# A change to a kernel

A Trainium2 kernel in raw Bass. Each change is traced through the code before it is run; then its result is given, and at the end why.

## The inputs

From the reference program:

~~~python
kernel_name = 'mk_hybrid_d2_jaxref_r8_2f9783'
~~~

The reference program's inputs, by name, type and shape:

~~~text
L0_attn_a_x: float32 [4, 512, 128]
L0_attn_a_w_qkv: float32 [128, 384]
L0_attn_a_w_proj: float32 [128, 128]
L0_attn_a_q_gamma: float32 [8]
L0_attn_a_q_beta: float32 [8]
L0_attn_a_k_gamma: float32 [8]
L0_attn_a_k_beta: float32 [8]
L0_attn_b_W_dq: float32 [128, 32]
L0_attn_b_W_uq: float32 [32, 128]
L0_attn_b_W_dkv: float32 [128, 32]
L0_attn_b_W_uk: float32 [32, 128]
L0_attn_b_W_uv: float32 [32, 128]
L0_attn_b_W_o: float32 [128, 128]
L0_ffn_Wqkv: float32 [6, 128, 3072]
L0_ffn_q_scale: float32 [6, 64]
L0_ffn_k_scale: float32 [6, 64]
L0_ffn_Wo: float32 [6, 1024, 128]
L0_ffn_ln_g: float32 [6, 128]
L0_ffn_ln_b: float32 [6, 128]
L0_ffn_W1: float32 [6, 128, 682]
L0_ffn_b1: float32 [6, 682]
L0_ffn_W2: float32 [6, 341, 128]
L0_ffn_b2: float32 [6, 128]
L1_attn_a_w_qkv: float32 [128, 384]
L1_attn_a_proj_matrix: float32 [16, 8, 32]
L1_attn_a_w_out: float32 [128, 128]
L1_attn_a_b_out: float32 [128]
L1_attn_b_w_qkv: float32 [3, 16, 8, 128]
L1_attn_b_w_o: float32 [128, 128]
L1_ffn_w_gate: int32 [384, 128]
L1_ffn_w_up: int32 [384, 128]
L1_ffn_w_down: int32 [128, 384]
~~~

## The kernel

This version passes the check below. Parts that the changes do not touch are left out, as marked.

~~~python
import numpy as np
from contextlib import ExitStack
import concourse.bass as bass
from concourse import mybir
from concourse.alu_op_type import AluOpType as ALU
F32 = mybir.dt.float32
BF16 = mybir.dt.bfloat16
I32 = mybir.dt.int32
ACT = mybir.ActivationFunctionType
AX = mybir.AxisListType
P = 128
BATCH, SEQ = 4, 512
TOK = BATCH * SEQ
EPS = 1e-5
DEPTH, HEADS, HD, WIN = 6, 16, 64, 32
INNER = HEADS * HD
QKV = 3 * INNER
FF = int(P * 4 * 2 / 3)
FF_ROWS = [min(P, FF - P * j) for j in range(3)]
UNITS = 4
TB = SEQ // P
SLOTS = UNITS * TB
KEYS = WIN + P
NEG = -1e30
SH, SD = 16, 8
SG = SH // 4
FF_LOADS = 12
NORM_SCALE = 2.0 ** 16
AHEAD = 80
class Events:
    def __init__(self, ctx, nc, name):
        self.sem = ctx.enter_context(nc.semaphore(name))
        self.start = 0
    def at(self, n):
        return n + self.start
    def past(self, n):
        self.start += n
class Counts:
    def __init__(self, eng, turn, per_turn):
        self.eng, self.turn, self.per_turn, self.bases, self.ahead = eng, turn, per_turn, {}, 0
    def next(self):
        after = Counts(self.eng, self.turn, self.per_turn)
        after.bases, after.ahead = self.bases, self.ahead + 1
        return after
    def wait(self, e, n):
        k = self.per_turn[e]
        if k not in self.bases:
            base = self.turn * k
            self.bases[k] = base if isinstance(base, int) else self.eng.snap(base)
        self.eng.wait_ge(e.sem, self.bases[k] + (e.start + n + self.ahead * k))
# ... lines 51 to 84 left out
class Core:
    def __init__(self, nc, ctx, d):
        self.nc, self.ctx, self.d = nc, ctx, d
        self.names = 0
        sb = self.sb
        self.x = sb(ctx, "x", [P, TOK])
        self.z = sb(ctx, "z", [P, TOK])
        self.ident = sb(ctx, "ident", [P, P])
        self.ident16 = sb(ctx, "ident16", [P, P], BF16)
        self.mean_w = sb(ctx, "mean_w", [P, P])
        self.small = sb(ctx, "small", [P, 8])
        self.ps = ctx.enter_context(nc.psum_tensor("ps", [P, 8, 512], F32))
        self.ev = {}
    def sb(self, ctx, name, shape, dt=F32):
        self.names += 1
        return ctx.enter_context(self.nc.sbuf_tensor(f"{name}_{self.names}", shape, dt))
    def events(self, *names):
        for n in names:
            if n not in self.ev:
                self.ev[n] = Events(self.ctx, self.nc, n)
        got = [self.ev[n] for n in names]
        return got[0] if len(got) == 1 else got
EPS_COL, LN_UP_COL = 0, 1
# ... lines 108 to 114 left out
        def _(sp):
            sp.dma_start(core.ident[:, :], d["identity"]).then_inc(loaded_id.sem, 16)
            sp.dma_start(xt[:, :, :], d["L0_attn_a_x"].rearrange("b (t p) c -> p (b t) c", p=P)).then_inc(loaded.sem, 16)
        @block.gpsimd
        def _(pool):
            pool.memset(core.mean_w[:, :], 1.0 / P).then_inc(made.sem, 1)
            pool.memset(core.small[:, EPS_COL:EPS_COL + 1], EPS).then_inc(made.sem, 1)
            pool.memset(core.small[:, LN_UP_COL:LN_UP_COL + 1], float(8.0 * np.log(2.0))).then_inc(made.sem, 1)
        @block.tensor
        def _(pe):
            pe.wait_ge(loaded_id.sem, 16)
            pe.wait_ge(loaded.sem, 16)
            for k in range(TOK // P):
                bank = k // 4 % 4
                last = pe.transpose(core.ps[:, bank, k % 4 * P:k % 4 * P + P], xt[:, k, :], core.ident[:, :])
                if k % 4 == 3:
                    last.then_inc(turned.sem, 1)
        @block.vector
        def _(dve):
            dve.wait_ge(loaded_id.sem, 16)
            dve.tensor_copy(core.ident16[:, :], core.ident[:, :])
            for b in range(BATCH):
                dve.wait_ge(turned.sem, b + 1)
                dve.tensor_copy(core.x[:, b * SEQ:(b + 1) * SEQ], core.ps[:, b, :]).then_inc(moved.sem, 1)
# ... lines 139 to 145 left out
        def _(pe):
            for k in range(TOK // P):
                last = pe.transpose(core.ps[:, k // 4, k % 4 * P:k % 4 * P + P], core.x[:, k * P:k * P + P], core.ident[:, :])
                if k % 4 == 3:
                    last.then_inc(turned.sem, 1)
        @block.vector
        def _(dve):
            for b in range(BATCH):
                dve.wait_ge(turned.sem, b + 1)
                dve.tensor_copy(yt[:, b * TB:b * TB + TB, :], core.ps[:, b, :].rearrange("p (t c) -> p t c", t=TB)).then_inc(moved.sem, 1)
        @block.sync
        def _(sp):
            for b in range(BATCH):
                sp.wait_ge(moved.sem, b + 1)
                sp.dma_start(d["out"][b].rearrange("(t p) c -> p t c", p=P), yt[:, b * TB:b * TB + TB, :]).then_inc(stored.sem, 16)
            sp.wait_ge(stored.sem, 16 * BATCH)
def normalise(core, add_z):
# ... lines 163 to 172 left out
        def _(pe):
            for b in range(BATCH):
                if add_z:
                    pe.wait_ge(added.sem, added.at(b + 1))
                pe.matmul(ps[:, b, :], core.mean_w[:, :], x[:, cols[b]], start=True, stop=True).then_inc(mean.sem, 1)
            for b in range(BATCH):
                pe.wait_ge(squared.sem, squared.at(b + 1))
                pe.matmul(ps[:, 4 + b, :], core.mean_w[:, :], q[:, cols[b]], start=True, stop=True).then_inc(var.sem, 1)
        @block.vector
        def _(dve):
            if add_z:
                for b in range(BATCH):
                    dve.tensor_tensor(x[:, cols[b]], x[:, cols[b]], z[:, cols[b]], ALU.add).then_inc(added.sem, 1)
            for b in range(BATCH):
                if add_z:
                    dve.wait_ge(added.sem, added.at(b + 1))
                dve.wait_ge(mean.sem, mean.at(b + 1))
                dve.tensor_tensor(c[:, cols[b]], x[:, cols[b]], ps[:, b, :], ALU.subtract).then_inc(centred.sem, 1)
            for b in range(BATCH):
                dve.wait_ge(rstd.sem, rstd.at(b + 1))
                dve.tensor_tensor(z[:, cols[b]], c[:, cols[b]], r[:, cols[b]], ALU.mult).then_inc(done.sem, 1)
        @block.scalar
        def _(act):
            act.preload_act_table_set("natural_log_exp_and_others")
            for b in range(BATCH):
                act.wait_ge(centred.sem, centred.at(b + 1))
                act.activation(q[:, cols[b]], c[:, cols[b]], ACT.Square).then_inc(squared.sem, 1)
            for b in range(BATCH):
                act.wait_ge(var.sem, var.at(b + 1))
                act.activation(r[:, cols[b]], ps[:, 4 + b, :], ACT.Ln, bias=core.small[:, EPS_COL:EPS_COL + 1]).then_inc(ln.sem, 1)
            for b in range(BATCH):
                act.wait_ge(ln.sem, ln.at(b + 1))
                act.activation(r[:, cols[b]], r[:, cols[b]], ACT.Exp, scale=-0.5).then_inc(rstd.sem, 1)
    if add_z:
        added.past(BATCH)
    for e in (mean, centred, squared, var, ln, rstd, done):
        e.past(BATCH)
def add_z_to_x(core):
    nc, x, z = core.nc, core.x, core.z
    with nc.Block() as block:
        @block.vector
        def _(dve):
            dve.tensor_tensor(x[:, :], x[:, :], z[:, :], ALU.add)
def local_block(core):
    nc, d, x, z, ps = core.nc, core.d, core.x, core.z, core.ps
    ev = core.events
    qk_ready, v_ready, tr_ready, s_ready, pt_ready, pbt_ready, av_ready, wo_ready, ff_mm = ev(
        "qk_ready", "v_ready", "tr_ready", "s_ready", "pt_ready", "pbt_ready", "av_ready", "wo_ready", "ff_mm")
    sq_done, v_kept, q_kept, exp_done, ln_done, inv_done, o_kept, ff_act = ev(
        "sq_done", "v_kept", "q_kept", "exp_done", "ln_done", "inv_done", "o_kept", "ff_act")
    rope_done, ss_done, ssc_done, k_kept, max_done, recip_done, pt_kept, pbt_kept, z_added, ff_dve, tables_done, xs_done, fs_done, shift_done = ev(
        "rope_done", "ss_done", "ssc_done", "k_kept", "max_done", "recip_done", "pt_kept", "pbt_kept", "z_added", "ff_dve", "tables_done", "xs_done", "fs_done", "shift_done")
    sum_done, qkr_done, pn_done, cleared = ev("sum_done", "qkr_done", "pn_done", "cleared")
    ld_wq, ld_scales, ld_wo, ld_ff, ld_tables = ev("ld_wq", "ld_scales", "ld_wo", "ld_ff", "ld_tables")
    per_slot = [qk_ready, tr_ready, s_ready, pt_ready, av_ready, sq_done, q_kept, ln_done, inv_done,
                rope_done, ss_done, ssc_done, k_kept, max_done, recip_done, pt_kept, sum_done, qkr_done, pn_done]
    per_turn = {exp_done: 2 * SLOTS, v_ready: 3 * UNITS, v_kept: 3 * UNITS, pbt_ready: UNITS, wo_ready: UNITS, o_kept: UNITS,
                pbt_kept: UNITS, z_added: UNITS, ff_mm: 9, ff_act: 7, ff_dve: 6, xs_done: 1, fs_done: 1}
    for e in per_slot:
        per_turn[e] = SLOTS
# ... lines 233 to 241 left out
    for e in owner:
        e.past(AHEAD)
    TURN_SLOTS = SLOTS + 2
    CLEARED = 7 + 11
    LAG_TR, LAG_KEEP, LAG_S, LAG_PT, LAG_AV = 1, 2, 3, 4, 5
    O_GROUP = {9: 0, 13: 1, 17: 2, 4: -1}
    WO_GROUP = {11: 0, 15: 1, 3: -2, 7: -1}
    behind = {s_ready: 1, max_done: 1, exp_done: 2, recip_done: 1, pn_done: 2, pt_ready: 2, pt_kept: 3,
              av_ready: 3, pbt_ready: 1, pbt_kept: 1, o_kept: 1, wo_ready: 2, z_added: 2}
    def item(s, lag, whole, rest=True):
        k = s - lag
        if 0 <= k < SLOTS:
            return k if whole else None
        if rest and k < 0 and k + TURN_SLOTS < SLOTS:
            return k + TURN_SLOTS - SLOTS
        return None
    PJ0, PJ1, TR0, TR1, SS, PO = ps[:, 0, :], ps[:, 1, :], ps[:, 2, :], ps[:, 3, :], (4, 5), (6, 7)
    def start_ahead(eng, who):
        for e, w in owner.items():
            if w == who:
                eng.sem_inc(e.sem, AHEAD - (behind[e] if e in behind else 0))
    def Turn(eng, l, b):
        return Counts(eng, l * BATCH + b, per_turn)
    def ff_weights(eng, turn):
        eng.wait_ge(ld_ff.sem, (turn.turn + (BATCH - 2)) // BATCH * (16 * FF_LOADS) + (ld_ff.start + 16))
    with ExitStack() as ctx:
# ... lines 268 to 310 left out
        def _(sp):
# ... lines 312 to 315 left out
            with sp.Fori(0, DEPTH) as l:
# ... lines 317 to 322 left out
                for s, name in enumerate(("L0_ffn_q_scale", "L0_ffn_k_scale")):
                    row = d[name][bass.ds(l, 1), :]
                    for e in range(2):
                        half = row[:, e * 32:e * 32 + 32].to_broadcast([P, 32])
                        sp.dma_start(scales[:, 0, s, e, :], half).then_inc(ld_scales.sem, 16)
                        sp.dma_start(scales[:, 1, s, 1 - e, :], half).then_inc(ld_scales.sem, 16)
# ... lines 329 to 394 left out
                def made(e, n):
                    turn.wait(e, n if whole else 0 if stats else -per_turn[e])
# ... lines 397 to 538 left out
        def _(act):
# ... lines 540 to 618 left out
            slot(turn, TURN_SLOTS - 1, False, False)
        def shifted(dve, to, at, row, sem):
            col = row * SEQ
            dve.tensor_scalar(to[0:64, at:at + SEQ], z[0:64, bass.ds(col, SEQ)], 1.0, None, ALU.mult)
            dve.tensor_scalar(to[64:P, at + 1:at + SEQ], z[64:P, bass.ds(col, SEQ - 1)], 1.0, None, ALU.mult).then_inc(sem, 1)
        def tails(dve):
            dve.tensor_copy(xtail[:, :, :], xs[:, WIN:].rearrange("p (t c) -> p t c", t=TB)[:, :, P - WIN:]).then_inc(xs_done.sem, 1)
        @block.vector
        def _(dve):
# ... lines 628 to 638 left out
            def slot(turn, s, whole, stats, b, before, two_before):
# ... lines 640 to 677 left out
                if s in WO_GROUP and (whole or WO_GROUP[s] < 0):
                    gg = WO_GROUP[s]
                    turn.wait(z_added, gg)
                    turn.wait(wo_ready, gg + 1)
                    row = bass.ds(before if gg < 0 else b * SEQ, SEQ)
                    dve.tensor_tensor(z[:, row], z[:, row], PJ1, ALU.add).then_inc(z_added.sem, 1)
                if whole and s < SLOTS:
                    turn.wait(inv_done, s - 1)
# ... lines 686 to 702 left out
                if s == TURN_SLOTS - 1:
# ... lines 704 to 708 left out
                    turn.wait(ff_mm, 9)
                    row = bass.ds(two_before, SEQ)
                    dve.scalar_tensor_tensor(z[:, row], PJ1, ffc[:, 2:3], z[:, row], ALU.add, ALU.add).then_inc(ff_dve.sem, 1)
            with dve.Fori(0, DEPTH) as l:
                dve.wait_ge(ld_scales.sem, l * 128 + (ld_scales.start + 128))
# ... lines 714 to 733 left out
    for e, k in per_turn.items():
        e.past(turns * k + (k if e in (xs_done, fs_done) else 2 * k if e in (ff_mm, ff_act, ff_dve) else 0))
    shift_done.past(1 + turns)
    tables_done.past(3 + 2 * DEPTH)
    cleared.past(CLEARED)
    ld_wq.past(16 + 16 * DEPTH)
    ld_scales.past(128 * DEPTH)
    ld_wo.past(16 * DEPTH)
    ld_ff.past(16 + 16 * FF_LOADS * DEPTH)
    ld_tables.past(64)
def swiglu(core, first):
    nc, d, x, z, ps = core.nc, core.d, core.x, core.z, core.ps
    ld_w, floated, scaled, turned, kept = core.events("sw_ld", "sw_floated", "sw_scaled", "sw_turned", "sw_kept")
    gate_mm, up_mm, y_mm, silu_done, h_done, added = core.events("sw_gate", "sw_up", "sw_y", "sw_silu", "sw_h", "sw_added")
    T = 3
    per_turn = {gate_mm: T, up_mm: T, silu_done: T, h_done: T, y_mm: 1, added: 1}
# ... lines 750 to 758 left out
            def _(sp):
                sp.dma_start(wi[:, 0, :, :], d["L1_ffn_w_gate"].rearrange("(t p) c -> p t c", p=P)).then_inc(ld_w.sem, 16)
                sp.dma_start(wi[:, 1, :, :], d["L1_ffn_w_up"].rearrange("(t p) c -> p t c", p=P)).then_inc(ld_w.sem, 16)
                sp.dma_start(wi[:, 2, :, :], d["L1_ffn_w_down"].rearrange("p (t c) -> p t c", c=P)).then_inc(ld_w.sem, 16)
            @block.vector
            def _(dve):
                dve.wait_ge(ld_w.sem, 48)
                dve.tensor_copy(wf[:, :, :, :], wi[:, :, :, :]).then_inc(floated.sem, 1)
                dve.wait_ge(floated.sem, 1)
                dve.tensor_scalar(wf[:, :, :, :], wf[:, :, :, :], float(np.float32(1.0 / 127.0)), None, ALU.mult).then_inc(scaled.sem, 1)
                for k in range(3):
                    dve.wait_ge(turned.sem, k + 1)
                    dve.tensor_copy(w[:, k, :, :], ps[:, k, 0:T * P].rearrange("p (t c) -> p t c", t=T)).then_inc(kept.sem, 1)
            @block.tensor
            def _(pe):
                pe.wait_ge(scaled.sem, 1)
                for k in range(3):
                    for t in range(T):
                        last = pe.transpose(ps[:, k, t * P:t * P + P], wf[:, k, t, :], core.ident[:, :])
                    last.then_inc(turned.sem, 1)
    for e in per_turn:
        e.past(AHEAD)
    with ExitStack() as ctx:
        sg = core.sb(ctx, "sg", [P, T, SEQ])
        sh = core.sb(ctx, "sh", [P, T, SEQ])
        block = ctx.enter_context(nc.Block())
        @block.tensor
        def _(pe):
            for e in (gate_mm, up_mm, y_mm):
                pe.sem_inc(e.sem, AHEAD)
            with pe.Fori(0, BATCH) as b:
                turn = Counts(pe, b, per_turn)
                zb = z[:, bass.ds(b * SEQ, SEQ)]
                for t in range(T):
                    turn.wait(silu_done, t + 1 - T)
                    pe.matmul(ps[:, t, :], w[:, 0, t, :], zb, start=True, stop=True).then_inc(gate_mm.sem, 1)
                    turn.wait(h_done, t + 1 - T)
                    pe.matmul(ps[:, T + t, :], w[:, 1, t, :], zb, start=True, stop=True).then_inc(up_mm.sem, 1)
                turn.wait(added, 0)
                for t in range(T):
                    turn.wait(h_done, t + 1)
                    last = pe.matmul(ps[:, 2 * T, :], w[:, 2, t, :], sh[:, t, :], start=t == 0, stop=t == T - 1)
                last.then_inc(y_mm.sem, 1)
        @block.scalar
        def _(act):
            act.sem_inc(silu_done.sem, AHEAD)
            act.preload_act_table(ACT.Silu)
            with act.Fori(0, BATCH) as b:
                turn = Counts(act, b, per_turn)
                for t in range(T):
                    turn.wait(gate_mm, t + 1)
                    turn.wait(h_done, t + 1 - T)
                    act.activation(sg[:, t, :], ps[:, t, :], ACT.Silu).then_inc(silu_done.sem, 1)
        @block.vector
        def _(dve):
            dve.sem_inc(h_done.sem, AHEAD)
            dve.sem_inc(added.sem, AHEAD)
            with dve.Fori(0, BATCH) as b:
                turn = Counts(dve, b, per_turn)
                for t in range(T):
                    turn.wait(y_mm, 0)
                    turn.wait(up_mm, t + 1)
                    turn.wait(silu_done, t + 1)
                    dve.tensor_tensor(sh[:, t, :], sg[:, t, :], ps[:, T + t, :], ALU.mult).then_inc(h_done.sem, 1)
                turn.wait(y_mm, 1)
                xb = x[:, bass.ds(b * SEQ, SEQ)]
                dve.tensor_tensor(xb, xb, ps[:, 2 * T, :], ALU.add).then_inc(added.sem, 1)
    for e, k in per_turn.items():
        e.past(BATCH * k)
PARTS = 3
STACK = PARTS * PARTS * SD
M_ROW = 96
def load_output_weights(core, sp, wp, w, sem):
    rows = w.rearrange("(g j c) m -> j c g m", g=SG, j=4)
    for j in range(4):
        sp.dma_start(wp[32 * j:32 * j + SD, :, :], rows[j]).then_inc(sem, 16)
def small_attention(core, kind):
    nc, d, x, z, ps = core.nc, core.d, core.x, core.z, core.ps
    causal = kind != "norm"
    ev = core.events
    scale = float(SD) ** -0.5
    n = "L0_attn_a" if kind == "norm" else "L0_attn_b" if kind == "latent" else "L1_attn_b"
    if causal:
        q_pieces = [[(3, 0)], [(0, 0), (2, P)], [(1, 0)]]
        k_pieces = [[(0, 0)], [(1, 0), (3, 3 * P)], [(2, 0)]]
        part = {j: (off, SEQ - P * j) for j, off in enumerate((0, 512, 1024, 896))}
    else:
        q_pieces = [[(i, 0)] for i in range(TB)]
        k_pieces = [[(j, 0)] for j in range(TB)]
        part = {j: (512 * j, SEQ) for j in range(TB)}
    width = 1280 if causal else 2048
    NP = len(q_pieces)
    Q_BANKS, K_BANKS, AV_BANK, MISC_BANK = (0, 1, 2), (3, 4, 5), 6, 7
    LAG = 7
    RING = 8 if causal else 6
    V_BANK = 1 if kind == "latent" else 2
    STEPS = SH + LAG + 2
    ld_w, prep_dve, prep_pe, prep_pool = ev("sa_ld_w", "sa_prep_dve", "sa_prep_pe", "sa_prep_pool")
    proj_mm, s_mm, mt_mm, st_mm, av_mm, sum_mm, y_mm = ev(
        "sa_proj_mm", "sa_s_mm", "sa_mt_mm", "sa_st_mm", "sa_av_mm", "sa_sum_mm", "sa_y_mm")
    proj_act, exp_done, out_kept, ln_done, recip_done = ev(
        "sa_proj_act", "sa_exp_done", "sa_out_kept", "sa_ln_done", "sa_recip_done")
    v_early = ev("sa_v_early")
    row_kept, v_kept, qk_normed, cut_done, max_done, mcut_done, out_normed, added = ev(
        "sa_row_kept", "sa_v_kept", "sa_qk_normed", "sa_cut_done", "sa_max_done", "sa_mcut_done", "sa_out_normed", "sa_added")
    ld_stack, ld_m = ev("sa_ld_stack", "sa_ld_m")
    n_mm = {"norm": 4, "latent": 2, "plain": 1}[kind]
    n_act = {"norm": 5, "latent": 2, "plain": 1}[kind]
    owner = {
        "pe": {proj_mm: n_mm, s_mm: NP * SH, mt_mm: SG, st_mm: NP * SH, av_mm: SG, sum_mm: SG, y_mm: 1},
        "act": {proj_act: n_act, exp_done: NP * SH, out_kept: SG, ln_done: SG, recip_done: SG},
        "dve": {row_kept: 1, v_early: 1, v_kept: 1, qk_normed: 1, cut_done: 5, max_done: NP * SH, mcut_done: 6 * SG, out_normed: SG, added: 1},
    }
    if kind != "norm":
        del owner["dve"][qk_normed]
    per_turn = {e: k for es in owner.values() for e, k in es.items()}
    for e in per_turn:
        e.past(AHEAD)
    loads = 2 * PARTS * PARTS
    LOOK_BACK = 2 * 16 * PARTS
    for e in (ld_stack, ld_m):
        e.past(LOOK_BACK)
    per_turn[ld_stack] = 16 * loads
    per_turn[ld_m] = 16 * PARTS * SG
    with ExitStack() as ctx:
        sb = lambda *a: core.sb(ctx, *a)
        w = sb("w", [P, 3, P])
        wp = sb("wp", [P, SG, P])
        gb = sb("gb", [P, 4])
        sums = sb("sums", [P, P])
        mean8 = sb("mean8", [P, P])
        cmask = sb("cmask", [P, P], BF16)
        qs = sb("qs", [P, 2, SH, SEQ], BF16)
        ks = sb("ks", [P, 2, SH, SEQ], BF16)
        vt = sb("vt", [P, SEQ])
        va = sb("va", [P, TB, SH, 32])
        hb = sb("hb", [P, SEQ])
        xf = sb("xf", [P, 2, SEQ])
        x1 = sb("x1", [P, 2, SEQ])
        cut = sb("cut", [P, PARTS, 2, SEQ], BF16)
        nm = sb("nm", [P, SH, TB])
        mf = sb("mf", [4 * TB, P])
        m1 = sb("m1", [4 * TB, P])
        mcut = sb("mcut", [4 * TB, 2, PARTS, P], BF16)
        pt = sb("pt", [P, RING, width])
        ou = sb("ou", [P, 2, SEQ])
        rr = sb("rr", [P, 2, SEQ])
        on = sb("on", [P, SG, SEQ])
        with ExitStack() as prep:
            tmp = core.sb(prep, "tmp", [P, 4, P])
            mean = core.sb(prep, "mean", [P, 2, SH])
            block = prep.enter_context(nc.Block())
            @block.gpsimd
            def _(pool):
                pool.memset(wp[:, :, :], 0.0).then_inc(prep_pool.sem, 1)
                pool.memset(va[:, :, :, :], 0.0).then_inc(prep_pool.sem, 1)
                pool.memset(qs[:, :, :, :], 0.0).then_inc(prep_pool.sem, 1)
                pool.memset(ks[:, :, :, :], 1.0).then_inc(prep_pool.sem, 1)
                pool.memset(tmp[:, 3, :], 0.0).then_inc(prep_pool.sem, 1)
                pool.wait_ge(prep_pool.sem, prep_pool.at(5))
                pool.memset(va[:, :, :, SD:SD + 1], 1.0).then_inc(prep_pool.sem, 1)
            @block.sync
            def _(sp):
                sp.dma_start(sums[:, :], d["sum_rows"]).then_inc(ld_w.sem, 16)
                if kind == "norm":
                    sp.dma_start(mean8[:, :], d["mean_of_8"]).then_inc(ld_w.sem, 16)
                    sp.dma_start(tmp[:, 0:3, :], d[f"{n}_w_qkv"].rearrange("p (s c) -> p s c", s=3)).then_inc(ld_w.sem, 16)
                    for col, name in enumerate(("q_gamma", "q_beta", "k_gamma", "k_beta")):
                        for c in range(SD):
                            sp.dma_start(gb[SH * c:SH * c + SH, col:col + 1], d[f"{n}_{name}"][c:c + 1].rearrange("(a c) -> a c", a=1).to_broadcast([SH, 1])).then_inc(ld_w.sem, 16)
                elif kind == "latent":
                    sp.dma_start(tmp[:, 0, :], d["causal"]).then_inc(ld_w.sem, 16)
                    sp.dma_start(w[:, 0, 0:32], d[f"{n}_W_dq"]).then_inc(ld_w.sem, 16)
                    sp.dma_start(w[:, 0, 32:64], d[f"{n}_W_dkv"]).then_inc(ld_w.sem, 16)
                    sp.dma_start(tmp[0:32, 1, :], d[f"{n}_W_uq"]).then_inc(ld_w.sem, 16)
                    sp.dma_start(tmp[0:32, 2, :], d[f"{n}_W_uk"]).then_inc(ld_w.sem, 16)
                    sp.dma_start(mean8[0:32, :], d[f"{n}_W_uv"]).then_inc(ld_w.sem, 16)
                else:
                    sp.dma_start(mean8[:, :], d["causal"]).then_inc(ld_w.sem, 16)
                    sp.dma_start(tmp[:, 0:3, :], d[f"{n}_w_qkv"].rearrange("s h c m -> (h c) s m")).then_inc(ld_w.sem, 16)
                    sp.dma_start(rr[:, 0, 0:P], d[f"{n}_w_o"]).then_inc(ld_w.sem, 16)
                sp.wait_ge(prep_pool.sem, prep_pool.at(1))
                if kind != "plain":
                    load_output_weights(core, sp, wp, d[f"{n}_w_proj" if kind == "norm" else f"{n}_W_o"], ld_w.sem)
            by_channel = lambda a: a.rearrange("p s (c h) -> p s h c", h=SH)
            n_ld = {"norm": 3 + 4 * SD + 4, "latent": 7 + 4, "plain": 4}[kind]
            @block.vector
            def _(dve):
                dve.wait_ge(ld_w.sem, ld_w.at(16 * n_ld))
                if kind == "norm":
                    heads = tmp[:, 0:2, :].rearrange("p s (h c) -> p s h c", c=SD)
                    dve.tensor_reduce(mean[:, :, :], heads, AX.X, ALU.add).then_inc(prep_dve.sem, 1)
                    dve.wait_ge(prep_dve.sem, prep_dve.at(1))
                    dve.tensor_scalar(mean[:, :, :], mean[:, :, :], 1.0 / SD, None, ALU.mult).then_inc(prep_dve.sem, 1)
                    dve.wait_ge(prep_dve.sem, prep_dve.at(2))
                    dve.tensor_tensor(by_channel(w[:, 0:2, :]), heads, mean[:, :, :, None].to_broadcast([P, 2, SH, SD]), ALU.subtract).then_inc(prep_dve.sem, 1)
                    dve.tensor_copy(w[:, 2, :], tmp[:, 2, :])
                    dve.tensor_scalar(gb[:, 0:2], gb[:, 0:2], scale, None, ALU.mult).then_inc(prep_dve.sem, 1)
                elif kind == "latent":
                    dve.tensor_copy(by_channel(w[0:32, 1:3, :]), tmp[0:32, 1:3, :].rearrange("p s (h c) -> p s h c", c=SD))
                    dve.tensor_copy(cmask[:, :], tmp[:, 0, :]).then_inc(prep_dve.sem, 1)
                else:
                    dve.tensor_copy(cmask[:, :], mean8[:, :]).then_inc(prep_dve.sem, 1)
                    dve.wait_ge(prep_pool.sem, prep_pool.at(5))
                    for g in range(SG):
                        if g:
                            dve.wait_ge(prep_pe.sem, prep_pe.at(1 + g))
                        dve.tensor_copy(tmp[:, 3, :].rearrange("p (j c) -> p j c", j=4)[:, :, 0:SD],
                                        rr[:, 0, g * 32:g * 32 + 32].rearrange("p (j c) -> p j c", j=4)).then_inc(prep_dve.sem, 1)
                    dve.wait_ge(prep_pe.sem, prep_pe.at(5))
                    dve.tensor_copy(by_channel(w[:, 0:2, :]), ps[:, 0, 0:2 * P].rearrange("p (s h c) -> p s h c", s=2, c=SD))
                    dve.tensor_copy(w[:, 2, :], ps[:, 0, 2 * P:3 * P])
                    dve.tensor_copy(wp[:, :, :], ps[:, 1, :].rearrange("p (g c) -> p g c", g=SG)).then_inc(prep_dve.sem, 1)
            if kind == "plain":
                @block.tensor
                def _(pe):
                    pe.wait_ge(ld_w.sem, ld_w.at(16 * n_ld))
                    for s in range(3):
                        last = pe.transpose(ps[:, 0, s * P:s * P + P], tmp[:, s, :], core.ident[:, :])
                    last.then_inc(prep_pe.sem, 1)
                    for g in range(SG):
                        pe.wait_ge(prep_dve.sem, prep_dve.at(2 + g))
                        pe.transpose(ps[:, 1, g * P:g * P + P], tmp[:, 3, :], core.ident[:, :]).then_inc(prep_pe.sem, 1)
            ld_w.past(16 * n_ld)
            prep_dve.past({"norm": 4, "latent": 1, "plain": 6}[kind])
            prep_pe.past(5 if kind == "plain" else 0)
            prep_pool.past(6)
        block = ctx.enter_context(nc.Block())
        def sums_by(k):
            return len([kk for kk in range(k) if kk - LAG >= 5 and (kk - LAG) % 4 == 1])
        def sum_of(pe, turn, gg, k):
            turn.wait(out_kept, gg + 1)
            turn.wait(mcut_done, 6 * min(k // 4, SG) - 5)
            turn.wait(ln_done, gg)
            pe.matmul(ps[:, MISC_BANK, :], sums[:, :], ou[:, gg % 2, :], start=True, stop=True).then_inc(sum_mm.sem, 1)
        @block.sync
        def _(sp):
            def stacks(nxt, row):
                nxt.wait(cut_done, 5)
                nxt.wait(st_mm, -NP * SH)
                for c in range(PARTS * PARTS):
                    rows = slice(SD * c, SD * c + SD)
                    for to, s, p in ((qs, 0, c // PARTS), (ks, 1, c % PARTS)):
                        sp.dma_start(to[rows, row % 2, :, :], cut[:, p, s, :]).then_inc(ld_stack.sem, 16)
            def maxima(turn, row):
                for g in range(SG):
                    turn.wait(mcut_done, 6 * g + 6)
                    for c in range(PARTS):
                        sp.dma_start(qs[M_ROW + c:M_ROW + c + 1, row % 2, 4 * g:4 * g + 4, :].rearrange("o h (i t) -> o (h i) t", i=TB), mcut[:, g % 2, c, :]).then_inc(ld_m.sem, 16)
            for e in (ld_stack, ld_m):
                sp.sem_inc(e.sem, LOOK_BACK)
            stacks(Counts(sp, 0, per_turn), 0)
            for b in range(BATCH - 1):
                turn = Counts(sp, b, per_turn)
                maxima(turn, b)
                stacks(turn.next(), b + 1)
            maxima(Counts(sp, BATCH - 1, per_turn), BATCH - 1)
        @block.tensor
        def _(pe):
            for e in owner["pe"]:
                pe.sem_inc(e.sem, AHEAD)
            def prepare(nxt, step):
                if step == 0:
                    nxt.wait(max_done, 0)
                    nxt.wait(row_kept, 1)
                    if kind == "latent":
                        pe.matmul(ps[0:32, 0, :], w[:, 0, 0:32], hb[:, :], start=True, stop=True)
                        pe.matmul(ps[0:32, 1, :], w[:, 0, 32:64], hb[:, :], start=True, stop=True).then_inc(proj_mm.sem, 1)
                    else:
                        for s in range(2):
                            last = pe.matmul(ps[:, s, :], w[:, s, :], hb[:, :], start=True, stop=True)
                        if kind == "norm":
                            last.then_inc(proj_mm.sem, 1)
                        else:
                            values(hb, w[:, 2, :])
                if step == 1 and kind == "latent":
                    nxt.wait(proj_act, 1)
                    pe.matmul(ps[:, 2, :], w[0:32, 1, :], xf[0:32, 0, :], start=True, stop=True)
                    pe.matmul(ps[:, 0, :], w[0:32, 2, :], xf[0:32, 1, :], start=True, stop=True)
                    values(xf[0:32, 1, :], mean8[0:32, :])
                if step in (1, 2) and kind == "norm":
                    nxt.wait(proj_act, step)
                    pe.matmul(ps[:, 2, :], mean8[:, :], x1[:, step - 1, :], start=True, stop=True).then_inc(proj_mm.sem, 1)
                if step == 3 and kind == "norm":
                    nxt.wait(proj_act, 3)
                    values(hb, w[:, 2, :])
            def values(rows, weights):
                for t in range(TB):
                    last = pe.matmul(ps[:, V_BANK, t * P:t * P + P], rows[:, t * P:t * P + P], weights, start=True, stop=True)
                last.then_inc(proj_mm.sem, 1)
            def row(turn, nxt, b):
                qsr = qs[:, b % 2, :, :]
                ksr = ks[:, b % 2, :, :]
                turn.wait(v_early, 1)
                turn.wait(ld_stack, 16 * loads)
                for k in range(STEPS):
                    if k < SH:
                        for n_, piece in enumerate(q_pieces):
                            n = NP * k + n_
                            turn.wait(max_done, max(n - 2, 0))
                            bank = ps[:, Q_BANKS[n % 3], :]
                            for i, col in piece:
                                keys = P * (i + 1) if causal else SEQ
                                if causal:
                                    pe.matmul(bank[:, col + i * P:col + i * P + P], core.ident16[:, :], cmask[:, :], start=True, stop=False, skip_group_check=True)
                                last = pe.matmul(bank[:, col:col + keys], qsr[0:STACK, k, i * P:i * P + P], ksr[0:STACK, k, 0:keys],
                                                 start=not causal, stop=True, skip_group_check=True)
                            last.then_inc(s_mm.sem, 1)
                    if k % 4 == 0 and 0 < k <= SH:
                        g = k // 4 - 1
                        turn.wait(max_done, NP * k)
                        if g == 0:
                            turn.wait(added, 0)
                        turn.wait(ln_done, sums_by(k))
                        pe.matmul(ps[0:4 * TB, MISC_BANK, 0:P], nm[:, 4 * g:4 * g + 4, :].rearrange("p h i -> p (h i)"), core.ident[:, :], start=True, stop=True).then_inc(mt_mm.sem, 1)
                    h = k - LAG
                    if 0 <= h < SH:
                        if h % 4 == 0:
                            turn.wait(ld_m, 16 * PARTS * (h // 4 + 1))
                        for n_, piece in enumerate(k_pieces):
                            n = NP * h + n_
                            turn.wait(exp_done, max(n - 2, 0))
                            bank = ps[:, K_BANKS[n % 3], :]
                            for j, col in piece:
                                q0 = P * j if causal else 0
                                cols = part[j][1]
                                if causal:
                                    pe.matmul(bank[:, col:col + P], cmask[:, :], core.ident16[:, :], start=True, stop=False, skip_group_check=True)
                                last = pe.matmul(bank[:, col:col + cols], ksr[0:M_ROW + PARTS, h, j * P:j * P + P],
                                                 qsr[0:M_ROW + PARTS, h, q0:SEQ], start=not causal, stop=True, skip_group_check=True)
                            last.then_inc(st_mm.sem, 1)
                    if h >= 4 and h % 4 == 0:
                        gg = h // 4 - 1
                        turn.wait(exp_done, 4 * NP * (gg + 1))
                        turn.wait(out_kept, gg)
                        turn.wait(v_kept, 1)
                        for j in range(TB):
                            off, cols = part[j]
                            for hh in range(4):
                                last = pe.matmul(ps[32 * hh:32 * hh + 32, AV_BANK, SEQ - cols:SEQ], va[:, j, 4 * gg + hh, :],
                                                 pt[:, (4 * gg + hh) % RING, off:off + cols], start=j == 0, stop=j == TB - 1, skip_group_check=True)
                        last.then_inc(av_mm.sem, 1)
                    if h >= 5 and h % 4 == 1:
                        sum_of(pe, turn, h // 4 - 1, k)
                    if nxt is not None and k > SH:
                        prepare(nxt, k - SH - 1)
                turn.wait(out_normed, SG)
                turn.wait(ln_done, SG)
                for gg in range(SG):
                    last = pe.matmul(ps[:, MISC_BANK, :], wp[:, gg, :], on[:, gg, :], start=gg == 0, stop=gg == SG - 1)
                last.then_inc(y_mm.sem, 1)
            first = Counts(pe, 0, per_turn)
            for step in range(4):
                prepare(first, step)
            for b in range(BATCH - 1):
                turn = Counts(pe, b, per_turn)
                row(turn, turn.next(), b)
            row(Counts(pe, BATCH - 1, per_turn), None, BATCH - 1)
        @block.scalar
        def _(act):
            for e in owner["act"]:
                act.sem_inc(e.sem, AHEAD)
            act.preload_act_table_set("natural_log_exp_and_others")
            def keep_out(turn, gg):
                turn.wait(av_mm, gg + 1)
                turn.wait(out_normed, gg - 1)
                act.activation(ou[:, gg % 2, :], ps[:, AV_BANK, :], ACT.Copy).then_inc(out_kept.sem, 1)
            def over_sum(turn, gg):
                turn.wait(sum_mm, gg + 1)
                act.activation(rr[:, gg % 2, :], ps[:, MISC_BANK, :], ACT.Ln).then_inc(ln_done.sem, 1)
                turn.wait(ln_done, gg + 1)
                act.activation(rr[:, gg % 2, :], rr[:, gg % 2, :], ACT.Exp, scale=-1.0).then_inc(recip_done.sem, 1)
            def prepare(nxt, step):
                if kind == "norm":
                    if step == 0:
                        nxt.wait(proj_mm, 1)
                        nxt.wait(cut_done, 0)
# ... lines 1136 to 1151 left out
                if kind != "norm" and step == 1:
# ... lines 1153 to 1156 left out
                    act.activation(xf[:, 1, :], ps[:, k_bank, :], ACT.Copy).then_inc(proj_act.sem, 1)
            def row(turn, nxt):
                for h in range(SH + 2):
                    if h < SH:
# ... lines 1161 to 1172 left out
                    if h >= 5 and h % 4 == 1:
                        over_sum(turn, h // 4 - 1)
                    if nxt is not None and 10 <= h < 14:
                        prepare(nxt, h - 10)
            first = Counts(act, 0, per_turn)
            for step in range(4):
                prepare(first, step)
            for b in range(BATCH - 1):
                turn = Counts(act, b, per_turn)
                row(turn, turn.next())
            row(Counts(act, BATCH - 1, per_turn), None)
        @block.vector
        def _(dve):
            for e in owner["dve"]:
                dve.sem_inc(e.sem, AHEAD)
            def keep_row(nxt, b):
                nxt.wait(proj_mm, 0)
                dve.tensor_scalar(hb[:, :], z[:, bass.ds(b * SEQ, SEQ)], 1.0, None, ALU.mult).then_inc(row_kept.sem, 1)
            def prepare(nxt):
                if kind == "norm":
                    nxt.wait(proj_act, 4)
                    dve.tensor_tensor(x1[:, :, :], ps[:, 0:2, :], xf[:, :, :], ALU.mult).then_inc(qk_normed.sem, 1)
                nxt.wait(proj_mm, n_mm)
                nxt.wait(v_kept, 0)
                if kind == "plain":
                    nxt.wait(proj_act, 1)
                dve.tensor_copy(vt[:, :], ps[:, V_BANK, :]).then_inc(v_early.sem, 1)
                nxt.wait(proj_act, n_act)
                nxt.wait(ld_stack, 0)
                dve.tensor_copy(cut[:, 0, :, :], xf[:, :, :]).then_inc(cut_done.sem, 1)
                nxt.wait(cut_done, 1)
                dve.tensor_tensor(x1[:, :, :], xf[:, :, :], cut[:, 0, :, :], ALU.subtract).then_inc(cut_done.sem, 1)
                nxt.wait(cut_done, 2)
                dve.tensor_copy(cut[:, 1, :, :], x1[:, :, :]).then_inc(cut_done.sem, 1)
                nxt.wait(cut_done, 3)
                dve.tensor_tensor(x1[:, :, :], x1[:, :, :], cut[:, 1, :, :], ALU.subtract).then_inc(cut_done.sem, 1)
                nxt.wait(cut_done, 4)
                dve.tensor_copy(cut[:, 2, :, :], x1[:, :, :]).then_inc(cut_done.sem, 1)
            def normed(turn, gg):
                turn.wait(recip_done, gg + 1)
                dve.tensor_tensor(on[:, gg, :], ou[:, gg % 2, :], rr[:, gg % 2, :], ALU.mult).then_inc(out_normed.sem, 1)
            def row(turn, nxt, b):
                turn.wait(v_early, 1)
                turn.wait(av_mm, 0)
                dve.tensor_copy(va[:, :, :, 0:SD], vt[:, :].rearrange("p (t h c) -> p t h c", t=TB, h=SH)).then_inc(v_kept.sem, 1)
                turn.wait(mt_mm, 0)
                for k in range(SH + 1):
                    if k < SH:
                        for n_, piece in enumerate(q_pieces):
                            n = NP * k + n_
                            turn.wait(s_mm, n + 1)
                            for i, col in piece:
                                keys = P * (i + 1) if causal else SEQ
                                last = dve.tensor_reduce(nm[:, k, i:i + 1], ps[:, Q_BANKS[n % 3], col:col + keys], AX.X, ALU.max, negate=True)
                            last.then_inc(max_done.sem, 1)
                    if k % 4 == 0 and k > 0:
                        g = k // 4 - 1
                        turn.wait(mt_mm, g + 1)
                        turn.wait(ld_m, 16 * PARTS * (g - 1))
                        mc = mcut[:, g % 2, :, :]
                        dve.tensor_copy(mf[:, :], ps[0:4 * TB, MISC_BANK, 0:P]).then_inc(mcut_done.sem, 1)
                        turn.wait(mcut_done, 6 * g + 1)
                        dve.tensor_copy(mc[:, 0, :], mf[:, :]).then_inc(mcut_done.sem, 1)
                        turn.wait(mcut_done, 6 * g + 2)
                        dve.tensor_tensor(m1[:, :], mf[:, :], mc[:, 0, :], ALU.subtract).then_inc(mcut_done.sem, 1)
                        turn.wait(mcut_done, 6 * g + 3)
                        dve.tensor_copy(mc[:, 1, :], m1[:, :]).then_inc(mcut_done.sem, 1)
                        turn.wait(mcut_done, 6 * g + 4)
                        dve.tensor_tensor(m1[:, :], m1[:, :], mc[:, 1, :], ALU.subtract).then_inc(mcut_done.sem, 1)
                        turn.wait(mcut_done, 6 * g + 5)
                        dve.tensor_copy(mc[:, 2, :], m1[:, :]).then_inc(mcut_done.sem, 1)
                if nxt is not None:
                    keep_row(nxt, b + 1)
                normed(turn, 0)
                normed(turn, 1)
                if nxt is not None:
                    prepare(nxt)
                normed(turn, 2)
                normed(turn, 3)
                turn.wait(y_mm, 1)
                xb = x[:, bass.ds(b * SEQ, SEQ)]
                dve.tensor_tensor(xb, xb, ps[:, MISC_BANK, :], ALU.add).then_inc(added.sem, 1)
            first = Counts(dve, 0, per_turn)
            keep_row(first, 0)
            prepare(first)
            for b in range(BATCH - 1):
                turn = Counts(dve, b, per_turn)
                row(turn, turn.next(), b)
            row(Counts(dve, BATCH - 1, per_turn), None, BATCH - 1)
    for e, k in per_turn.items():
        e.past(BATCH * k)
def linear_attention(core):
    nc, d, x, z, ps = core.nc, core.d, core.x, core.z, core.ps
    ev = core.events
    ld_w, prep_pool, prep_dve = ev("la_ld_w", "la_prep_pool", "la_prep_dve")
    proj_mm, feat_mm, kv_mm, out_mm, sum_mm, y_mm = ev("la_proj_mm", "la_feat_mm", "la_kv_mm", "la_out_mm", "la_sum_mm", "la_y_mm")
    qk_kept, exp_done, out_kept, ln_done, recip_done = ev("la_qk_kept", "la_exp_done", "la_out_kept", "la_ln_done", "la_recip_done")
    row_kept, v_kept, feat_done, kv_kept, out_normed, added = ev(
        "la_row_kept", "la_v_kept", "la_feat_done", "la_kv_kept", "la_out_normed", "la_added")
    TILES = TB + SG
    owner = {
        "pe": {proj_mm: 2, feat_mm: TILES, kv_mm: 1, out_mm: SG, sum_mm: SG, y_mm: 1},
        "act": {qk_kept: 1, exp_done: TILES, out_kept: SG, ln_done: SG, recip_done: SG},
        "dve": {row_kept: 1, v_kept: 1, feat_done: TILES, kv_kept: 1, out_normed: SG, added: 1},
    }
    per_turn = {e: k for es in owner.values() for e, k in es.items()}
    for e in per_turn:
        e.past(AHEAD)
    KV_BANK, SUM_BANK = 2, 3
    with ExitStack() as ctx:
        sb = lambda *a: core.sb(ctx, *a)
        w = sb("w", [P, 3, P])
        wp = sb("wp", [P, SG, P])
        feat_w = sb("feat_w", [P, SH, 32])
        hoc = sb("hoc", [P, SH])
        pm = sb("pm", [P, 32])
        own = sb("own", [P, P])
# ... lines 1290 to 1300 left out
        on = sb("on", [P, 2, SEQ])
        block = ctx.enter_context(nc.Block())
        @block.gpsimd
        def _(pool):
            pool.memset(wp[:, :, :], 0.0).then_inc(prep_pool.sem, 1)
            pool.memset(cols[:, 1:2], 1e-8).then_inc(prep_pool.sem, 1)
            pool.memset(va[:, :, :, :], 0.0).then_inc(prep_pool.sem, 1)
            pool.wait_ge(prep_pool.sem, prep_pool.at(3))
            pool.memset(va[:, :, :, SD:SD + 1], 1.0).then_inc(prep_pool.sem, 1)
        @block.sync
        def _(sp):
            sp.dma_start(w[:, :, :], d["L1_attn_a_w_qkv"].rearrange("p (s c) -> p s c", s=3)).then_inc(ld_w.sem, 16)
            sp.dma_start(pm[:, :], d["L1_attn_a_proj_matrix"].rearrange("h c f -> (h c) f")).then_inc(ld_w.sem, 16)
            sp.dma_start(hoc[:, :], d["head_of_channel"]).then_inc(ld_w.sem, 16)
            sp.dma_start(own[:, :], d["own_head"]).then_inc(ld_w.sem, 16)
            sp.dma_start(sums[:, :], d["sum_rows"]).then_inc(ld_w.sem, 16)
            sp.dma_start(cols[:, 0:1], d["L1_attn_a_b_out"].rearrange("(c a) -> c a", a=1)).then_inc(ld_w.sem, 16)
            sp.wait_ge(prep_pool.sem, prep_pool.at(1))
            load_output_weights(core, sp, wp, d["L1_attn_a_w_out"], ld_w.sem)
        @block.tensor
# ... lines 1321 to 1369 left out
        def _(act):
            for e in owner["act"]:
                act.sem_inc(e.sem, AHEAD)
            act.preload_act_table_set("natural_log_exp_and_others")
            act.wait_ge(prep_pool.sem, prep_pool.at(2))
            with act.Fori(0, BATCH) as b:
                turn = Counts(act, b, per_turn)
                turn.wait(proj_mm, 1)
                turn.wait(feat_mm, 0)
                act.activation(qk[:, :, :], ps[:, 0:2, :], ACT.Copy).then_inc(qk_kept.sem, 1)
                for i in range(TILES):
                    turn.wait(feat_mm, i + 1)
                    turn.wait(feat_done, i - 1)
                    act.activation(fe[:, i % 2, :], ps[:, 4 + i % 4, :], ACT.Exp)
                    act.activation(fr[:, i % 2, :], ps[:, 4 + i % 4, :], ACT.Relu).then_inc(exp_done.sem, 1)
                for g in range(SG + 1):
                    if g < SG:
                        turn.wait(out_mm, g + 1)
                        turn.wait(out_normed, g - 1)
                        act.activation(ou[:, g % 2, :], ps[:, g % 2, :], ACT.Copy).then_inc(out_kept.sem, 1)
                    if g >= 1:
                        turn.wait(sum_mm, g)
                        act.activation(rr[:, (g - 1) % 2, :], ps[:, SUM_BANK, :], ACT.Ln, bias=cols[:, 1:2]).then_inc(ln_done.sem, 1)
                        turn.wait(ln_done, g)
                        act.activation(rr[:, (g - 1) % 2, :], rr[:, (g - 1) % 2, :], ACT.Exp, scale=-1.0).then_inc(recip_done.sem, 1)
        @block.vector
        def _(dve):
            for e in owner["dve"]:
                dve.sem_inc(e.sem, AHEAD)
            dve.wait_ge(ld_w.sem, ld_w.at(160))
            dve.wait_ge(prep_pool.sem, prep_pool.at(4))
            dve.tensor_tensor(feat_w[:, :, :], pm[:, None, :].to_broadcast([P, SH, 32]),
                              hoc[:, :, None].to_broadcast([P, SH, 32]), ALU.mult).then_inc(prep_dve.sem, 1)
            with dve.Fori(0, BATCH) as b:
                turn = Counts(dve, b, per_turn)
                turn.wait(proj_mm, 0)
                dve.tensor_scalar(hb[:, :], z[:, bass.ds(b * SEQ, SEQ)], 1.0, None, ALU.mult).then_inc(row_kept.sem, 1)
                turn.wait(proj_mm, 2)
                turn.wait(kv_mm, 0)
                dve.tensor_copy(va[:, :, :, 0:SD], ps[:, SUM_BANK, :].rearrange("p (t h c) -> p t h c", t=TB, h=SH)).then_inc(v_kept.sem, 1)
                for i in range(TILES):
                    turn.wait(exp_done, i + 1)
                    turn.wait(kv_mm, 0)
                    if i >= TB:
                        turn.wait(out_mm, i - TB + 1 - SG)
                    dve.scalar_tensor_tensor(feats[:, i, :], fe[:, i % 2, :], 1.0, fr[:, i % 2, :], ALU.min, ALU.add).then_inc(feat_done.sem, 1)
                turn.wait(kv_mm, 1)
                turn.wait(out_mm, 0)
                dve.tensor_tensor(kv[:, :, :], ps[:, KV_BANK, :].rearrange("p (g c) -> p g c", g=SG),
                                  own[:, None, :].to_broadcast([P, SG, P]), ALU.mult).then_inc(kv_kept.sem, 1)
                for g in range(SG):
                    turn.wait(recip_done, g + 1)
                    dve.tensor_tensor(on[:, g % 2, :], ou[:, g % 2, :], rr[:, g % 2, :], ALU.mult).then_inc(out_normed.sem, 1)
                turn.wait(y_mm, 1)
                xb = x[:, bass.ds(b * SEQ, SEQ)]
                dve.scalar_tensor_tensor(xb, ps[:, KV_BANK, :], cols[:, 0:1], xb, ALU.add, ALU.add).then_inc(added.sem, 1)
    for e, k in per_turn.items():
        e.past(BATCH * k)
    ld_w.past(160)
    prep_pool.past(4)
    prep_dve.past(1)
_INS = ["L0_attn_a_x", "L0_attn_a_w_qkv", "L0_attn_a_w_proj", "L0_attn_a_q_gamma", "L0_attn_a_q_beta",
        "L0_attn_a_k_gamma", "L0_attn_a_k_beta", "L0_attn_b_W_dq", "L0_attn_b_W_uq", "L0_attn_b_W_dkv",
# ... lines 1433 to 1457 left out
def kernel(**inputs):
# ... lines 1459 to 1466 left out
    for name, a in laid.items():
        arrays[f"in_{name}"] = a
        d[name] = nc.dram_tensor(f"in_{name}", a.shape, _mybir.dt.from_np(a.dtype), kind="ExternalInput").ap()
    d["out"] = nc.dram_tensor("out", (BATCH, SEQ, P), _mybir.dt.float32, kind="ExternalOutput").ap()
# ... lines 1471 to 1474 left out
~~~

## The check

Each version is built for the chip and then run in the instruction-level simulator with its race detector on. The run must end, and the outputs must be finite and agree with the reference within bounds. A version can fail by a data race, a semaphore race, a deadlock, NaN or inf, wrong values, a read of memory that it has not written, or a refusal by the build. The simulator fills memory that was never written with NaN and refuses most reads of bytes that still belong to an earlier tile.

## Change 1, to the kernel above

~~~diff
--- before.py
+++ after.py
@@ -827,7 +827,7 @@
         e.past(BATCH * k)
 PARTS = 3
 STACK = PARTS * PARTS * SD
-M_ROW = 96
+M_ROW = STACK
 def load_output_weights(core, sp, wp, w, sem):
     rows = w.rearrange("(g j c) m -> j c g m", g=SG, j=4)
     for j in range(4):
@@ -849,7 +849,7 @@
     width = 1280 if causal else 2048
     NP = len(q_pieces)
     Q_BANKS, K_BANKS, AV_BANK, MISC_BANK = (0, 1, 2), (3, 4, 5), 6, 7
-    LAG = 7
+    LAG = 8
     RING = 8 if causal else 6
     V_BANK = 1 if kind == "latent" else 2
     STEPS = SH + LAG + 2
@@ -861,7 +861,7 @@
     v_early = ev("sa_v_early")
     row_kept, v_kept, qk_normed, cut_done, max_done, mcut_done, out_normed, added = ev(
         "sa_row_kept", "sa_v_kept", "sa_qk_normed", "sa_cut_done", "sa_max_done", "sa_mcut_done", "sa_out_normed", "sa_added")
-    ld_stack, ld_m = ev("sa_ld_stack", "sa_ld_m")
+    ld_stack, *ld_m = ev("sa_ld_stack", "sa_ld_m_even", "sa_ld_m_odd")
     n_mm = {"norm": 4, "latent": 2, "plain": 1}[kind]
     n_act = {"norm": 5, "latent": 2, "plain": 1}[kind]
     owner = {
@@ -876,10 +876,11 @@
         e.past(AHEAD)
     loads = 2 * PARTS * PARTS
     LOOK_BACK = 2 * 16 * PARTS
-    for e in (ld_stack, ld_m):
+    for e in (ld_stack, *ld_m):
         e.past(LOOK_BACK)
     per_turn[ld_stack] = 16 * loads
-    per_turn[ld_m] = 16 * PARTS * SG
+    for e in ld_m:
+        per_turn[e] = 16 * PARTS * SG // 2
     with ExitStack() as ctx:
         sb = lambda *a: core.sb(ctx, *a)
         w = sb("w", [P, 3, P])
@@ -912,10 +913,8 @@
             def _(pool):
                 pool.memset(wp[:, :, :], 0.0).then_inc(prep_pool.sem, 1)
                 pool.memset(va[:, :, :, :], 0.0).then_inc(prep_pool.sem, 1)
-                pool.memset(qs[:, :, :, :], 0.0).then_inc(prep_pool.sem, 1)
-                pool.memset(ks[:, :, :, :], 1.0).then_inc(prep_pool.sem, 1)
                 pool.memset(tmp[:, 3, :], 0.0).then_inc(prep_pool.sem, 1)
-                pool.wait_ge(prep_pool.sem, prep_pool.at(5))
+                pool.wait_ge(prep_pool.sem, prep_pool.at(3))
                 pool.memset(va[:, :, :, SD:SD + 1], 1.0).then_inc(prep_pool.sem, 1)
             @block.sync
             def _(sp):
@@ -944,6 +943,7 @@
             n_ld = {"norm": 3 + 4 * SD + 4, "latent": 7 + 4, "plain": 4}[kind]
             @block.vector
             def _(dve):
+                dve.memset(ks[64:96, :, :, :], 1.0)
                 dve.wait_ge(ld_w.sem, ld_w.at(16 * n_ld))
                 if kind == "norm":
                     heads = tmp[:, 0:2, :].rearrange("p s (h c) -> p s h c", c=SD)
@@ -959,7 +959,7 @@
                     dve.tensor_copy(cmask[:, :], tmp[:, 0, :]).then_inc(prep_dve.sem, 1)
                 else:
                     dve.tensor_copy(cmask[:, :], mean8[:, :]).then_inc(prep_dve.sem, 1)
-                    dve.wait_ge(prep_pool.sem, prep_pool.at(5))
+                    dve.wait_ge(prep_pool.sem, prep_pool.at(3))
                     for g in range(SG):
                         if g:
                             dve.wait_ge(prep_pe.sem, prep_pe.at(1 + g))
@@ -982,7 +982,7 @@
             ld_w.past(16 * n_ld)
             prep_dve.past({"norm": 4, "latent": 1, "plain": 6}[kind])
             prep_pe.past(5 if kind == "plain" else 0)
-            prep_pool.past(6)
+            prep_pool.past(4)
         block = ctx.enter_context(nc.Block())
         def sums_by(k):
             return len([kk for kk in range(k) if kk - LAG >= 5 and (kk - LAG) % 4 == 1])
@@ -1004,8 +1004,8 @@
                 for g in range(SG):
                     turn.wait(mcut_done, 6 * g + 6)
                     for c in range(PARTS):
-                        sp.dma_start(qs[M_ROW + c:M_ROW + c + 1, row % 2, 4 * g:4 * g + 4, :].rearrange("o h (i t) -> o (h i) t", i=TB), mcut[:, g % 2, c, :]).then_inc(ld_m.sem, 16)
-            for e in (ld_stack, ld_m):
+                        sp.dma_start(qs[M_ROW + c:M_ROW + c + 1, row % 2, 4 * g:4 * g + 4, :].rearrange("o h (i t) -> o (h i) t", i=TB), mcut[:, g % 2, c, :]).then_inc(ld_m[g % 2].sem, 16)
+            for e in (ld_stack, *ld_m):
                 sp.sem_inc(e.sem, LOOK_BACK)
             stacks(Counts(sp, 0, per_turn), 0)
             for b in range(BATCH - 1):
@@ -1074,7 +1074,7 @@
                     h = k - LAG
                     if 0 <= h < SH:
                         if h % 4 == 0:
-                            turn.wait(ld_m, 16 * PARTS * (h // 4 + 1))
+                            turn.wait(ld_m[h // 4 % 2], 16 * PARTS * (h // 8 + 1))
                         for n_, piece in enumerate(k_pieces):
                             n = NP * h + n_
                             turn.wait(exp_done, max(n - 2, 0))
@@ -1228,7 +1228,7 @@
                     if k % 4 == 0 and k > 0:
                         g = k // 4 - 1
                         turn.wait(mt_mm, g + 1)
-                        turn.wait(ld_m, 16 * PARTS * (g - 1))
+                        turn.wait(ld_m[g % 2], 16 * PARTS * (g // 2))
                         mc = mcut[:, g % 2, :, :]
                         dve.tensor_copy(mf[:, :], ps[0:4 * TB, MISC_BANK, 0:P]).then_inc(mcut_done.sem, 1)
                         turn.wait(mcut_done, 6 * g + 1)
~~~

### Trace

1. Hunks in diff order.
 - `M_ROW = STACK`: 96 becomes 72, the partition of the maxima rows in `qs` and `ks`.
 - `LAG = 8`: `STEPS` becomes 26, `h = k - 8`; touches every PE step after the scores, `sums_by`, and bank 7.
 - `ld_stack, *ld_m = ev(...)`: one semaphore becomes two, with `past(LOOK_BACK)` on each and 96 per turn.
 - Pool memsets of `qs` and `ks` go; the `prep_pool` counts become 3 and 4.
 - `dve.memset(ks[64:96, ...], 1.0)` is new.
 - The wait for `tmp` moves from 5 to 3.
 - `maxima` increments `ld_m[g % 2]`; `sem_inc` covers both.
 - The PE wait is on `ld_m[h // 4 % 2]`, the DVE wait on `ld_m[g % 2]`.

2. Rows read against rows written. S reads `qsr[0:STACK]` and `ksr[0:STACK]`, rows 0..71. The transposed matmul reads `0:M_ROW + PARTS`, 0..74. `stacks` writes `rows = slice(8c, 8c+8)`, c = 0..8: rows 0..71 of one parity, all heads and columns. `maxima` writes `qs` rows 72, 73, 74, heads 4g..4g+3. `ks` rows 72..74 come from the memset, which covers both parities. With the `qs` memset gone, is any row unwritten? 0..71 plus 72..74 is exactly 75 rows, so no gap. The old rows 72..95 needed the zero fill; none past 74 is read now.

3. The memset's order. `ks[64:96]` overlaps the stack rows 64..71. Could it land after a stack DMA? The memset is in the prep block's DVE stream, first instruction. Row 0's stack DMAs sit in the next block and wait `cut_done` 5, incremented by later DVE instructions. The Trainium skill states VectorE's queue is strict FIFO, with a held start after each op, so those increments come after the memset. PE reads rows 72..74 only after `ld_stack`, downstream of the same increments. The operand is bf16 in SBUF, 32 partitions from 64, no input: legal.

4. `prep_pool`. Increments: `wp` 1, `va` 2, `tmp` 3, then a wait at 3, then the ones in `va`, 4. `past(4)` matches. The `sp` wait at 1 still means `wp`; the plain wait at 3 means `tmp[:, 3, :]` is zeroed. The same base serves the next kind, since the increments total 4. Closed.

5. `ld_m` arithmetic. Each group adds 3 × 16 = 48 on its parity; two groups per parity per turn, 96, as `per_turn[e] = 16 * PARTS * SG // 2`. Start gains 96 and `sem_inc` gives 96. Final `past(BATCH * k)` adds 384, equal to four turns. The two names are new keys in `per_turn`, so both advance.
 - PE: h=0 even ≥48 (g=0); h=4 odd ≥48 (g=1); h=8 even ≥96 (g=2); h=12 odd ≥96 (g=3). Right.
 - DVE: g=0 and 1 wait 0, meaning the previous turn's g=2 and g=3; g=2 waits even 48, g=3 odd 48. Each guards the last user of `mcut[:, g % 2]`.

6. Can another increment meet these waits? DMAs of g+2 issue after `mcut_done` of g+2, which lies behind the DVE wait for all 48 of g. So only three DMAs per semaphore are in flight and each threshold needs all of them. The skill's rule on two DMAs sharing a semaphore is satisfied: no partial threshold is used.

7. PE steps by hand with LAG 8.
 - k=4: mt g=0. k=8: mt g=1 precedes st h=0, which needs g=0's DMAs. DVE makes those after its step 4, needing only mt at k=4.
 - k=12: mt g=2, then st h=4 (g=1 from k=8), then av 0.
 - k=13: sum 0, waits `mcut_done` 6·3−5 = 13, the copy of g=2, already multiplied at k=12.
 - k=16: mt g=3 waits `sums_by(16)` = 1 (kk=13), so Ln of sum 0 has read bank 7. Then st h=8, av 1.
 - k=17: sum 1 waits 19, g=3's copy, and `ln_done` 1.
 - k=20, 24: av 2, 3; k=21, 25: sums 2, 3. 25 is the last trip, so four sums and four avs are reached.
 Bank 7 alternates with a wait at each change. mt to mt is covered by `max_done` NP·k: head 7's reduction follows g=0's whole cut chain on DVE.

8. Does `prepare` now start too early against ACT? PE runs step s at k=17+s, now h=9+s instead of 10+s. ACT runs step s at its h=10+s, behind exp of that head.
 - PE step 1 at k=18 waits `proj_act` 1; st h=10 is issued earlier in that step, so ACT can finish exp 10 and do its step 0. Step 0's `proj_mm` 1 came at k=17.
 - Step 2 at k=19 waits 2, after st h=11; step 3 at k=20 waits 3, after st h=12 and av 2.
 A stall would need `proj_act` s to come from ACT step s or later. Part of ACT's `prepare` is left out. In norm, bank 2 is written at steps 1 and 2, so count 2 naturally belongs to ACT step 1 and count 3 to step 2. In latent, the printed `step == 1` branch carries the second of two counts and leaves the first to step 0. Nothing printed puts them later.

9. DVE side. `keep_row` follows DVE step 16, which needs mt at k=16; PE waits `row_kept` at k=17. `normed(0)` and `normed(1)` need sums at k=13 and 17, the latter before `prepare` in that step. DVE `prepare` waits `n_act`, reached at ACT h≤13, which needs `out_normed` 1 at most by the printed `gg - 1`. No cycle appears.

10. Ring of `pt`: exp, st and av keep their positions in h, so RING 6 and 8 see the same distances. The score banks 0..2 are taken by `prepare` only after `nxt.wait(max_done, 0)`, all maxima of the turn.

11. Overwriting `qs` rows 72..74 of a parity two rows later: `mcut_done` there follows that row's mt, which PE completes after the older st matmuls, as matmuls complete in program order. The neighbouring S reads stop at row 71.

12. Weighing. No certain fault was found. The riskiest access is the read of rows 72..74 without a full prefill, closed by `dve.memset(ks[64:96, :, :, :], 1.0)` and the maxima DMAs. The leftover risk is the tighter alignment of PE `prepare` with the unprinted ACT steps. The forecast is a pass.

Verdict before the run: it passes the check (chance of passing: 87 in 100).

### Result

The version passed the check.

## Why change 1 passed

A near version failed with a semaphore race:

~~~text
SemaphoreRace: SP (I-285) increments semaphore 139:sa_ld_m from 144 to 160 and is not ordered after PE (I-508)'s wait for it >= 144, which can be met by SP (I-281) (incremented it to 112), SP (I-282) (incremented it to 128), SP (I-283) (incremented it to 144) and also by SP (I-282) (incremented it to 128), SP (I-283) (incremented it to 144) and this update: on hardware the wait may pass after either.
~~~

From that version to this one:

~~~diff
--- before.py
+++ after.py
@@ -862,5 +862,5 @@
     row_kept, v_kept, qk_normed, cut_done, max_done, mcut_done, out_normed, added = ev(
         "sa_row_kept", "sa_v_kept", "sa_qk_normed", "sa_cut_done", "sa_max_done", "sa_mcut_done", "sa_out_normed", "sa_added")
-    ld_stack, ld_m = ev("sa_ld_stack", "sa_ld_m")
+    ld_stack, *ld_m = ev("sa_ld_stack", "sa_ld_m_even", "sa_ld_m_odd")
     n_mm = {"norm": 4, "latent": 2, "plain": 1}[kind]
     n_act = {"norm": 5, "latent": 2, "plain": 1}[kind]
@@ -877,8 +877,9 @@
     loads = 2 * PARTS * PARTS
     LOOK_BACK = 2 * 16 * PARTS
-    for e in (ld_stack, ld_m):
+    for e in (ld_stack, *ld_m):
         e.past(LOOK_BACK)
     per_turn[ld_stack] = 16 * loads
-    per_turn[ld_m] = 16 * PARTS * SG
+    for e in ld_m:
+        per_turn[e] = 16 * PARTS * SG // 2
     with ExitStack() as ctx:
         sb = lambda *a: core.sb(ctx, *a)
@@ -1004,6 +1005,6 @@
                     turn.wait(mcut_done, 6 * g + 6)
                     for c in range(PARTS):
-                        sp.dma_start(qs[M_ROW + c:M_ROW + c + 1, row % 2, 4 * g:4 * g + 4, :].rearrange("o h (i t) -> o (h i) t", i=TB), mcut[:, g % 2, c, :]).then_inc(ld_m.sem, 16)
-            for e in (ld_stack, ld_m):
+                        sp.dma_start(qs[M_ROW + c:M_ROW + c + 1, row % 2, 4 * g:4 * g + 4, :].rearrange("o h (i t) -> o (h i) t", i=TB), mcut[:, g % 2, c, :]).then_inc(ld_m[g % 2].sem, 16)
+            for e in (ld_stack, *ld_m):
                 sp.sem_inc(e.sem, LOOK_BACK)
             stacks(Counts(sp, 0, per_turn), 0)
@@ -1074,5 +1075,5 @@
                     if 0 <= h < SH:
                         if h % 4 == 0:
-                            turn.wait(ld_m, 16 * PARTS * (h // 4 + 1))
+                            turn.wait(ld_m[h // 4 % 2], 16 * PARTS * (h // 8 + 1))
                         for n_, piece in enumerate(k_pieces):
                             n = NP * h + n_
@@ -1228,5 +1229,5 @@
                         g = k // 4 - 1
                         turn.wait(mt_mm, g + 1)
-                        turn.wait(ld_m, 16 * PARTS * (g - 1))
+                        turn.wait(ld_m[g % 2], 16 * PARTS * (g // 2))
                         mc = mcut[:, g % 2, :, :]
                         dve.tensor_copy(mf[:, :], ps[0:4 * TB, MISC_BANK, 0:P]).then_inc(mcut_done.sem, 1)
~~~

The place most likely to break is PE's wait for the maxima rows. With `LAG = 8`, at k=8 PE issues group 1's transpose before it reaches the h=0 wait. DVE can then cut group 1 and SP can send its DMAs while group 0's are still landing: in the near version DVE's wait before group 1 was `16 * PARTS * (g - 1)`, which is 0.

On the single `sa_ld_m`, the wait for 144 is 96 + 48, group 0's three DMAs (I-281 to I-283: 112, 128, 144). I-285 takes it from 144 to 160, so it follows those three, and by the order of `maxima` it is group 1's first DMA. The message says I-282, I-283 and I-285 could also meet the wait, with I-281 still outstanding. With LAG 7 the h=0 wait stood at k=7, ahead of that transpose, and this protected the single semaphore.

`.then_inc(ld_m[g % 2].sem, 16)` gives neighbouring groups different semaphores. Group g+2 shares one with g, but DVE's `turn.wait(ld_m[g % 2], 16 * PARTS * (g // 2))` holds its cut until all 48 of g have arrived. The message reports the fault, and the rule against it is in the Trainium skill's DMA page: one semaphore per in-flight slot.

On a chip. No chip run of this version is shown, and a pass in the simulator leaves that open.

The trace in hindsight. Step 6 decided it: three DMAs per semaphore in flight, and each threshold needs all of them. Step 7 had the other half, "mt g=1 precedes st h=0", though it was not joined to the need for two semaphores.

Step 3 has a false phrase, "a held start after each op". The skill holds an instruction only under its start-quadrant and pointer-scalar conditions. Here the memset's output starts in quadrant 2 and the next DVE output in quadrant 0, so the next op is held anyway.

These counts recompute: 48 and 96 per parity, 13 and 19 on `mcut_done`, `sums_by(16)` = 1. Step 8 rested on left-out ACT lines ("naturally belongs"), and step 9 used the unprinted place of `keep_out`. The pass settles both for the simulator.

To carry over. When a larger lag lets a later group's DMAs be issued before an earlier group's wait, check whether both count on one semaphore; if so, look for a wait that collects the whole earlier group before the later DMAs are issued.
